# A change to a kernel

A Trainium2 kernel in raw Bass. Each change is traced through the code before it is run; then its result is given, and at the end why.

## The inputs

From the reference program:

~~~python
kernel_name = 'mk_rec_standalone_d1_rec_r8_3c8f42'
~~~

The reference program's inputs, by name, type and shape:

~~~text
r_dense: float32 [2048, 13]
r_sparse_idx: int32 [2048, 26]
L0_rec_emb: float32 [26, 12500, 64]
L0_rec_Wb0: float32 [13, 512]
L0_rec_bb0: float32 [512]
L0_rec_Wb1: float32 [512, 256]
L0_rec_bb1: float32 [256]
L0_rec_Wb2: float32 [256, 64]
L0_rec_bb2: float32 [64]
L0_rec_Wt0: float32 [415, 512]
L0_rec_bt0: float32 [512]
L0_rec_Wt1: float32 [512, 256]
L0_rec_bt1: float32 [256]
L0_rec_Wt2: float32 [256, 1]
L0_rec_bt2: float32 [1]
~~~

## The kernel

This version passes the check below. Parts that the changes do not touch are left out, as marked.

~~~python
from contextlib import ExitStack
import concourse.bass as bass
from concourse import mybir
import numpy as np
ALU = mybir.AluOpType
ACT = mybir.ActivationFunctionType
F32 = mybir.dt.float32
I32 = mybir.dt.int32
U8 = mybir.dt.uint8
P = 128
BATCH = 2048
TABLES = 26
VOCAB = 12500
DIM = 64
DENSE = 13
B0, B1 = 512, 256
T0, T1 = 512, 256
STEP = 2 * P
STEPS = BATCH // STEP
CHUNK = 4 * P
CHUNKS = BATCH // CHUNK
FIRST_CHUNKS = CHUNKS // 2
VECS = TABLES + 1
DSLOT = TABLES
SLOTS = 32
DELTAS = (VECS - 1) // 2
WRAP = VECS + DELTAS
PAIR_TILES = 3
PAIR_ROWS = DELTAS * VECS // PAIR_TILES
D_ROWS = DIM + 1
BOTTOM_LOADS = 7
RUNS = [(t, min(4, TABLES - t)) for t in range(0, TABLES, 4)]
NR = len(RUNS)
FETCHED = TABLES - 1
GATHERED = [min(n, FETCHED - t) for t, n in RUNS]
HEAD = 4
HEAD_COLS = 2 * RUNS[HEAD][0]
STEP_COLS = 2 * FETCHED
ROW_BYTES = 4 * DIM
PARTS = 4
PART = P // PARTS
PACE = 11
# ... lines 43 to 56 stand in the diff
        for i in range(VECS):
            j = (i + delta) % VECS
            hi, lo = max(i, j), min(i, j)
            tile, row = divmod((delta - 1) * VECS + i, PAIR_ROWS)
            order[tile, row] = DIM + hi * (hi - 1) // 2 + lo
    order[PAIR_TILES, 0:DIM] = np.arange(DIM)
    order[PAIR_TILES, DIM] = DIM + DELTAS * VECS
    return order
def build(nc, x, idx, fetch_idx, emb, wb0, bb0, wb1, bb1, wb2, bb2, wt0, wt1, bt1, wt2, bt2, out):
    emb_rows = emb.rearrange("t v d -> (t v) d")
    emb_bytes = emb.rearrange("t v d -> (t v d)").bitcast(U8)
    with ExitStack() as ctx:
        def sb(name, shape, dt=F32):
            return ctx.enter_context(nc.sbuf_tensor(name, shape, dt))
        def ps(name, shape):
            return ctx.enter_context(nc.psum_tensor(name, shape, F32))
        def sem(name):
            return ctx.enter_context(nc.semaphore(name))
        wb0_sb = sb("wb0_sb", [DENSE, B0])
        wb1_sb = sb("wb1_sb", [P, B0 // P, B1])
        wb2_sb = sb("wb2_sb", [P, B1 // P, DIM])
        wt0_sb = sb("wt0_sb", [P, PAIR_TILES + 1, T0])
        wt1_sb = sb("wt1_sb", [P, T0 // P, T1])
        bb0_sb = sb("bb0_sb", [P, B0 // P])
        bb1_sb = sb("bb1_sb", [P, B1 // P])
        bb2_sb = sb("bb2_sb", [DIM, 1])
        bt1_sb = sb("bt1_sb", [1, T1])
        wt2_sb = sb("wt2_sb", [P, T1])
        bt2_sb = sb("bt2_sb", [P, 1])
        ident = sb("ident", [P, P])
        ones = sb("ones", [P, P])
        idx_raw = sb("idx_raw", [P, IDX_COLS], I32)
# ... lines 89 to 94 stand in the diff
        late_fetch_base = sb("late_fetch_base", [2 * PARTS, PART], I32)
        fetched = sb("fetched", [P, STEPS, 2 * DIM])
        x_t = sb("x_t", [DENSE, BATCH])
        hb0 = sb("hb0", [P, B0 // P, CHUNK])
        hb1 = sb("hb1", [P, B1 // P, CHUNK])
        d_all = sb("d_all", [DIM, BATCH])
        d_t = sb("d_t", [D_ROWS, 2, P])
        rows = sb("rows", [P, TABLES, 2 * DIM])
        vecs_st = sb("vecs_st", [P, P, SLOTS])
        vecs_mv = sb("vecs_mv", [P, P, 2, VECS])
        gram_s = [sb(f"gram_s{u}", [P, WRAP * SLOTS]) for u in range(2)]
        feat = sb("feat", [P, 2, DELTAS * VECS])
        feat_t = sb("feat_t", [PAIR_ROWS, 2, PAIR_TILES, P])
        ht0_t = sb("ht0_t", [P, T0 // P, P])
        ht1_w = sb("ht1_w", [P, T1])
        logits = sb("logits", [P, 2 * STEPS])
        probs = sb("probs", [P, 2 * STEPS])
        ps_turn = [ps(f"ps_turn{b}", [P, 4, P]) for b in range(2)]
        ps_gram = ps("ps_gram", [P, 2, 512])
# ... lines 114 to 121 left out
        filled = sem("filled")
        table_ready = sem("table_ready")
        ident_ready = sem("ident_ready")
        pads_ready = sem("pads_ready")
        idx_done = sem("idx_done")
# ... lines 127 to 135 stand in the diff
        fetch_landed = [[sem(f"fetch_landed{h}_{i}") for i in range(STEPS)] for h in range(2)]
        late_fetch_landed = sem("late_fetch_landed")
        late_fetch_base_ready = sem("late_fetch_base_ready")
        fetched_moved = sem("fetched_moved")
# ... lines 140 to 145 left out
        d_placed = sem("d_placed")
        d_copied = sem("d_copied")
        vecs_act = sem("vecs_act")
        vecs_dve = sem("vecs_dve")
# ... lines 150 to 168 left out
        ps_b0 = [ps_gram[:, 0, :], ps_gram[:, 1, :], ps_feat[0][:, :, :].rearrange("p a c -> p (a c)"),
                 ps_feat[1][:, :, :].rearrange("p a c -> p (a c)")]
        ps_b2 = ps_turn[0][0:DIM, :, :].rearrange("p a c -> p (a c)")
# ... lines 172 to 179 left out
        def turned_rows(r):
            first, n = RUNS[r]
            bank = ps_turn[r % 2]
            yield vecs_st[:, :, first:first + n].rearrange("p c t -> p t c"), bank[:, 0:n, :]
            for h in range(2):
                part = slice(DIM * h, DIM * (h + 1))
# ... lines 186 to 204 stand in the diff
                min_val=0, max_val=(TABLES * VOCAB - 1) * ROW_BYTES,
                skip_runtime_bounds_check_because="the indices were clamped to their table on the chip")
            return places
        def landing(i, h, p):
            return fetched[p:p + 1, i, h * DIM:(h + 1) * DIM].bitcast(U8)
        turned_tiles = [bank[0:PAIR_ROWS, 0, :] for bank in (ps_feat[1], ps_turn[0], ps_turn[1])]
        def unrolled_last(k):
            lo, hi = TILE_DELTAS[k:k + 2]
            return (feat[:, 1, lo * VECS:hi * VECS].rearrange("p (e i) -> p e i", e=hi - lo),
                    bass.AP(gram_s[1], SLOTS * (lo + 1), [[WRAP * SLOTS, P], [SLOTS, hi - lo], [SLOTS + 1, VECS]]))
        def keep_pace(engine, part):
            i, n = divmod(PACE * part, STEP_COLS)
            i, r = divmod(i * NR + min(n // 8, NR - 1) - 1, NR)
            if i >= 0:
                engine.wait_ge(rows_landed[r], (i + 1) * (32 * GATHERED[r]))
        def unrolled_pairs(u):
            return (feat[:, u, :].rearrange("p (e i) -> p e i", e=DELTAS),
                    bass.AP(gram_s[u], SLOTS, [[WRAP * SLOTS, P], [SLOTS, DELTAS], [SLOTS + 1, VECS]]))
        block = ctx.enter_context(nc.Block())
        @block.sync
        def _(sp):
            sp.dma_start(idx_raw[:, 0:STEP_COLS], idx[:, 0:STEP_COLS]).then_inc(idx_loaded, 16)
            sp.dma_start(fetch_raw[:, :], fetch_idx).then_inc(fetch_idx_loaded, 16)
            sp.dma_start(idx_raw[:, STEP_COLS:], idx[:, STEP_COLS:]).then_inc(idx_rest_loaded, 16)
            sp.dma_start(wb0_sb[:, :], wb0).then_inc(bottom_loaded, 16)
            sp.dma_start(wb1_sb[:, :, :], wb1.rearrange("(k p) n -> p k n", p=P)).then_inc(bottom_loaded, 16)
            sp.dma_start(wb2_sb[:, :, :], wb2.rearrange("(k p) n -> p k n", p=P)).then_inc(bottom_loaded, 16)
            sp.dma_start(wt0_sb[:, :, :], wt0.rearrange("k p n -> p k n")).then_inc(top_loaded, 16)
            sp.dma_start(wt1_sb[:, :, :], wt1.rearrange("(k p) n -> p k n", p=P)).then_inc(top_loaded, 16)
            sp.wait_ge(fetch_done, 5)
            for i in range(STEPS):
                for q in range(PARTS):
                    keep_pace(sp, i * PARTS + q)
                    places = load_places(mybir.EngineType.SP, 0, q, i)
                    for j in range(PART):
                        sp.dma_start(landing(i, 0, q * PART + j), emb_bytes[bass.ds(places[j], ROW_BYTES)])\
                            .then_inc(fetch_landed[0][i], 16)
            sp.wait_ge(rows_turned, STEPS * NR)
            for jj in range(4):
# ... lines 244 to 274 stand in the diff
                    for r in range(lo, hi):
# ... lines 276 to 297 stand in the diff
                for m in range(B0 // P):
                    nc.tensor.matmul(ps_b0[m], wb0_sb[:, m * P:(m + 1) * P], x_t[:, bass.ds(c * CHUNK, CHUNK)],
                                     start=True, stop=True).then_inc(b0_summed, 1)
            def bottom_12(c, last=False):
                pe.wait_ge(b0_relu, c + 1)
                for m in range(B1 // P):
                    for k in range(B0 // P):
                        summed = nc.tensor.matmul((ps_t0, ps_t1)[m][:, :], wb1_sb[:, k, m * P:(m + 1) * P],
                                                  hb0[:, k, :], start=(k == 0), stop=(k == B0 // P - 1))
                    summed.then_inc(b1_summed, 1)
                if not last:
                    bottom_0(c + 1)
                pe.wait_ge(b1_relu, c + 1)
                for k in range(B1 // P):
                    summed = nc.tensor.matmul(ps_b2, wb2_sb[:, k, :], hb1[:, k, :],
                                              start=(k == 0), stop=(k == B1 // P - 1))
                summed.then_inc(b2_summed, 1)
            def turn(i, r):
                first, n = RUNS[r]
                pe.wait_ge(rows_landed[r], (i + 1) * (32 * GATHERED[r]))
                if r == NR - 1:
                    pe.wait_ge(fetched_moved, i + 1)
                if r >= 2:
                    pe.wait_ge(vecs_dve, i * NR + (r - 1))
# ... lines 322 to 353 stand in the diff
                    pe.wait_ge(d_placed, i + 1)
                else:
                    pe.wait_ge(gram_turned, i * 4 + 2)
                for b in range(2):
                    for g in range(HALF // 2):
                        for v in range(4):
                            c = 64 * u + 16 * v + b * (HALF // 2) + g
                            summed = nc.tensor.matmul(
                                ps_gram[32 * v:32 * v + 32, b, g * 2 * VECS:(g + 1) * 2 * VECS],
                                vecs_st[:, c, :], vecs_mv[:, c, :, :].rearrange("p h t -> p (h t)"),
# ... lines 364 to 399 stand in the diff
                    nc.tensor.matmul(ps_feat[1][:, 2:4, :].rearrange("p a c -> p (a c)"), wt1_sb[:, 0, 0:P], wt1_sb[:, 0, :],
                                     start=True, stop=True)
            def turn_feat_last():
                pe.wait_ge(first_tile_packed, 1)
                nc.tensor.transpose(turned_tiles[0], feat[:, 1, 0:PAIR_ROWS], ident[:, :]).then_inc(first_tile_turned, 1)
                pe.wait_ge(feat_packed, STEPS * 2)
                nc.tensor.transpose(turned_tiles[1], feat[:, 1, PAIR_ROWS:2 * PAIR_ROWS], ident[:, :]).then_inc(feat_turned, 1)
                pe.wait_ge(last_tile_packed, 1)
                nc.tensor.transpose(turned_tiles[2], feat[:, 1, 2 * PAIR_ROWS:], ident[:, :]).then_inc(last_tile_turned, 1)
            def top_0_d_last(m):
                if m % 2 == 0:
                    pe.wait_ge((t0_low, t0_high)[m // 2], STEPS * 2 - 1)
                nc.tensor.matmul(top_0_blocks_last(m // 2)[:, m % 2, :], wt0_sb[0:D_ROWS, PAIR_TILES, m * P:(m + 1) * P],
                                 d_t[:, 1, :], start=(m % 2 == 0), stop=False)
            def top_0_last(k, m):
                last = k == PAIR_TILES - 1
                summed = nc.tensor.matmul(top_0_blocks_last(m // 2)[:, m % 2, :], wt0_sb[0:PAIR_ROWS, k, m * P:(m + 1) * P],
                                          feat_t[:, 1, k, :], start=False, stop=(last and m % 2 == 1))
                if last and m % 2 == 1:
                    summed.then_inc(t0_summed, 1)
            def turn_feat(i, u):
                pe.wait_ge(feat_packed, i * 2 + u + 1)
                for k in range(PAIR_TILES):
                    turned = nc.tensor.transpose(ps_feat[u][0:PAIR_ROWS, k, :],
                                                 feat[:, u, k * PAIR_ROWS:(k + 1) * PAIR_ROWS], ident[:, :])
                turned.then_inc(feat_turned, 1)
            def top_0(i, u, blocks=range(T0 // P)):
                for m in blocks:
                    if m == 0 and u == 0:
                        pe.wait_ge(d_copied, i + 1)
# ... lines 430 to 435 left out
                    for k in range(PAIR_TILES):
                        summed = nc.tensor.matmul(top_0_blocks(u, m // 2)[:, m % 2, :],
                                                  wt0_sb[0:PAIR_ROWS, k, m * P:(m + 1) * P],
                                                  feat_t[:, u, k, :], start=False, stop=(k == PAIR_TILES - 1))
                    if m % 2 == 1:
                        summed.then_inc(t0_summed, 1)
            def top_1_bias(i, u):
                if u == 1:
                    pe.wait_ge(logit_ready, i * 2 + 1)
                nc.tensor.matmul(ps_t1[:, 0:T1], ones[0:1, :], bt1_sb[:, :], start=True, stop=False)
            def top_1_sum(i, u):
                for k in range(T0 // P):
                    if k == 0:
                        pe.wait_ge(t0_low, i * 2 + u + 1)
                    if k == 2:
                        pe.wait_ge(t0_high, i * 2 + u + 1)
                    summed = nc.tensor.matmul(ps_t1[:, 0:T1], ht0_t[:, k, :], wt1_sb[:, k, :],
                                              start=False, stop=(k == T0 // P - 1))
                summed.then_inc(t1_summed, 1)
            def top_1(i, u):
                top_1_bias(i, u)
                top_1_sum(i, u)
# ... lines 458 to 470 left out
            def land(i, turn_run):
# ... lines 472 to 475 left out
                top_1(i - 1, 0)
# ... lines 477 to 479 left out
                top_1(i - 1, 1)
# ... lines 481 to 486 left out
                turn_feat(i, 0)
                turn_feat(i, 1)
            def last_step():
                i = STEPS - 1
# ... lines 491 to 525 stand in the diff
                for m in range(T0 // P):
                    top_0_last(0, m)
                pe.wait_ge(feat_moved, STEPS * 2)
# ... lines 529 to 533 left out
                top_1_sum(i, 1)
# ... lines 535 to 540 left out
            pe.wait_ge(top_loaded, 16 * 5)
            with pe.Fori(1, STEPS - 1) as i:
                step(i)
# ... lines 544 to 560 stand in the diff
                act.wait_ge(rest_turned, 1)
                nc.scalar.activation(*unrolled_last(2), ACT.Copy).then_inc(last_tile_packed, 1)
# ... lines 563 to 575 stand in the diff
            def move_feat(i, u):
                act.wait_ge(feat_turned, i * 2 + u + 1)
                nc.scalar.activation(feat_t[:, u, :, :], ps_feat[u][0:PAIR_ROWS, 0:PAIR_TILES, :],
                                     ACT.Copy).then_inc(feat_moved, 1)
            def relu_top(i, u, blocks=None):
                act.wait_ge(t0_summed, i * 4 + 2 * u + 1)
                nc.scalar.activation(ht0_t[:, 0:2, :], blocks or top_0_blocks(u, 0), ACT.Relu).then_inc(t0_low, 1)
# ... lines 583 to 604 stand in the diff
            act.dma_start(x_t[:, :], x).then_inc(bottom_loaded, 16)
            act.dma_start(bb0_sb[:, :], bb0).then_inc(bottom_loaded, 16)
            act.dma_start(bb1_sb[:, :], bb1).then_inc(bottom_loaded, 16)
# ... lines 608 to 614 left out
            for i in range(STEPS):
                for q in range(PARTS):
                    keep_pace(act, i * PARTS + q)
                    places = load_places(mybir.EngineType.Activation, 1, q, i)
                    for j in range(PART):
                        act.dma_start(landing(i, 1, q * PART + j), emb_bytes[bass.ds(places[j], ROW_BYTES)])\
# ... lines 621 to 629 left out
        def _(dve):
            def bottom_0(c):
                for m in range(B0 // P):
                    dve.wait_ge(b0_summed, c * 4 + m + 1)
                    moved = nc.vector.tensor_scalar(hb0[:, m, :], ps_b0[m], bb0_sb[:, m:m + 1], 0.0, ALU.add, ALU.max)
                moved.then_inc(b0_relu, 1)
            def bottom_12(c, last=False):
                for m in range(B1 // P):
                    dve.wait_ge(b1_summed, c * 2 + m + 1)
                    moved = nc.vector.tensor_scalar(hb1[:, m, :], (ps_t0, ps_t1)[m][:, :], bb1_sb[:, m:m + 1], 0.0,
                                                    ALU.add, ALU.max)
                moved.then_inc(b1_relu, 1)
# ... lines 642 to 644 left out
                nc.vector.tensor_scalar(d_all[:, bass.ds(c * CHUNK, CHUNK)], ps_b2, bb2_sb[:, 0:1], 0.0,
                                        ALU.add, ALU.max).then_inc(d_ready, 1)
            def place_d(i):
                for h in range(2):
                    d = d_all[:, bass.ds(i * STEP + h * P, P)]
                    part = slice(DIM * h, DIM * (h + 1))
                    nc.vector.tensor_copy(vecs_st[part, :, DSLOT], d)
                    placed = nc.vector.tensor_copy(vecs_mv[part, :, h, DSLOT], d)
                placed.then_inc(d_placed, 1)
            def copy_d(i):
                d = d_all[:, bass.ds(i * STEP, STEP)]
                nc.vector.tensor_copy(d_t[0:DIM, :, :].rearrange("d u (c h) -> d u c h", h=2),
                                      d.rearrange("d (h u c) -> d u c h", h=2, u=2)).then_inc(d_copied, 1)
            def move_fetched(i):
                for h in range(2):
                    dve.wait_ge(fetch_landed[h][i], 16 * P)
                dve.wait_ge(rows_turned, i * NR + NR)
                nc.vector.tensor_copy(rows[:, FETCHED, :], fetched[:, i, :]).then_inc(fetched_moved, 1)
            def spread(i, r):
                dve.wait_ge(rows_turned, i * NR + r + 1 + NR)
                for to, source in turned_rows(r):
                    moved = nc.vector.tensor_copy(to, source)
# ... lines 667 to 676 stand in the diff
            def move_feat_last():
                dve.wait_ge(first_tile_turned, 1)
                nc.vector.tensor_copy(feat_t[:, 1, 0, :], turned_tiles[0]).then_inc(first_tile_moved, 1)
                dve.wait_ge(last_tile_turned, 1)
                nc.vector.tensor_copy(feat_t[:, 1, 2, :], turned_tiles[2]).then_inc(last_tile_moved, 1)
            def turn_gram_last():
                dve.wait_ge(gram_summed, STEPS * 2)
                wrapped = gram_s[1][:, VECS * SLOTS:WRAP * SLOTS]
                n = TILE_DELTAS[1]
                nc.vector.transpose(gram_s[1][:, 0:VECS * SLOTS], unit_products(VECS)).then_inc(gram_turned, 1)
                nc.vector.transpose(wrapped[:, 0:n * SLOTS], unit_products(n)).then_inc(gram_turned, 1)
                nc.vector.transpose(wrapped[:, n * SLOTS:], unit_products(DELTAS)[:, n:]).then_inc(rest_turned, 1)
            def turn_gram(i, u):
                dve.wait_ge(gram_summed, i * 2 + u + 1)
                nc.vector.transpose(gram_s[u][:, 0:VECS * SLOTS], unit_products(VECS)).then_inc(gram_turned, 1)
                nc.vector.transpose(gram_s[u][:, VECS * SLOTS:WRAP * SLOTS], unit_products(DELTAS))\
# ... lines 693 to 703 left out
            def relu_high(i, u, blocks=None):
                dve.wait_ge(t0_summed, i * 4 + 2 * u + 2)
                nc.vector.tensor_scalar(ht0_t[:, 2:4, :], blocks or top_0_blocks(u, 1), 0.0, None, ALU.max)\
                    .then_inc(t0_high, 1)
            def logit(i, u):
                dve.wait_ge(t1_summed, i * 2 + u + 1)
                nc.vector.scalar_tensor_tensor(out=ht1_w[:, :], in0=ps_t1[:, 0:T1], scalar=0.0, in1=wt2_sb[:, :],
                                               op0=ALU.max, op1=ALU.mult,
                                               accum_out=logits[:, bass.ds(i * 2 + u, 1)]).then_inc(logit_ready, 1)
# ... lines 713 to 719 left out
            def first_step():
# ... lines 721 to 725 left out
                for c in range(FIRST_CHUNKS, CHUNKS):
                    bottom_12(c, last=(c == CHUNKS - 1))
# ... lines 728 to 730 left out
                spread(0, NR - 1)
                products(0)
            def step(i):
                spread(i, 0)
                place_d(i)
                relu_low(i - 1, 0)
                relu_high(i - 1, 0)
# ... lines 738 to 741 left out
                relu_high(i - 1, 1)
# ... lines 743 to 745 left out
                copy_d(i)
                move_fetched(i)
                spread(i, 5)
                spread(i, 6)
# ... lines 750 to 784 stand in the diff
                nc.vector.tensor_scalar(neg, raw, 0, VOCAB, ALU.is_lt, ALU.mult).then_inc(idx_done, 1)
                dve.wait_ge(idx_done, n * 2 + 1)
                nc.vector.scalar_tensor_tensor(out=raw, in0=raw, scalar=VOCAB - 1, in1=neg,
# ... lines 788 to 794 stand in the diff
                    nc.vector.scalar_tensor_tensor(out=idx_row[:, a:b], in0=idx_raw[:, a:b], scalar=0, in1=idx_base[:, a:b],
                                                   op0=ALU.max, op1=ALU.add).then_inc(idx_ready, 1)
                if n == 0:
                    raw, neg, at = fetch_raw[:, :], fetch_neg[:, :], fetch_at[:, :]
                    dve.wait_ge(fetch_idx_loaded, 16)
                    nc.vector.tensor_scalar(neg, raw, 0, VOCAB, ALU.is_lt, ALU.mult).then_inc(fetch_done, 1)
                    dve.wait_ge(fetch_done, 1)
                    nc.vector.scalar_tensor_tensor(out=raw, in0=raw, scalar=VOCAB - 1, in1=neg,
                                                   op0=ALU.min, op1=ALU.add).then_inc(fetch_done, 1)
                    dve.wait_ge(fetch_done, 2)
                    most = STEPS * PART
                    nc.vector.tensor_scalar(neg[:, 0:most], raw[:, 0:most], 0, FETCHED * VOCAB, ALU.max, ALU.add)\
                        .then_inc(fetch_done, 1)
                    dve.wait_ge(late_fetch_base_ready, 1)
                    nc.vector.scalar_tensor_tensor(out=neg[:, most:], in0=raw[:, most:], scalar=0, in1=late_fetch_base[:, :],
                                                   op0=ALU.max, op1=ALU.add).then_inc(fetch_done, 1)
                    dve.wait_ge(fetch_done, 4)
                    nc.vector.tensor_scalar(at, neg, ROW_BYTES, None, ALU.mult).then_inc(fetch_done, 1)
            nc.vector.memset(vecs_mv[:, :, :, :], 0.0).then_inc(pads_ready, 1)
            nc.vector.memset(vecs_st[:, :, VECS:SLOTS], 0.0).then_inc(pads_ready, 1)
            nc.vector.memset(d_t[DIM:D_ROWS, :, :], 1.0).then_inc(pads_ready, 1)
# ... lines 816 to 826 left out
def kernel(**inputs):
    import concourse.bacc as bacc
    from concourse.bass_utils import run_bass_kernel_spmd as run
    def get(name):
# ... lines 831 to 850 stand in the diff
        "bb0": np.ascontiguousarray(get("L0_rec_bb0").reshape(B0 // P, P).T),
        "wb1": get("L0_rec_Wb1"),
        "bb1": np.ascontiguousarray(get("L0_rec_bb1").reshape(B1 // P, P).T),
        "wb2": get("L0_rec_Wb2"),
        "bb2": get("L0_rec_bb2").reshape(DIM, 1),
        "wt0": wt0_rows[top_row_order()],
        "wt1": get("L0_rec_Wt1"),
        "bt1": get("L0_rec_bt1").reshape(1, T1),
        "wt2": get("L0_rec_Wt2").reshape(T1),
        "bt2": get("L0_rec_bt2").reshape(1),
# ... lines 861 to 864 left out
    out = nc.dram_tensor("out_0", (BATCH,), F32, kind="ExternalOutput").ap()
# ... lines 866 to 868 left out
~~~

## The check

Each version is built for the chip and then run in the instruction-level simulator with its race detector on. The run must end, and the outputs must be finite and agree with the reference within bounds. A version can fail by a data race, a semaphore race, a deadlock, NaN or inf, wrong values, a read of memory that it has not written, or a refusal by the build. The simulator fills memory that was never written with NaN and refuses most reads of bytes that still belong to an earlier tile. The race detector takes semaphore waits and drains, with what follows from them, as order. Queue order serves between TensorE's matmuls and transposes, except in the row-tile case below; on another engine it does not order a compute instruction's write after an earlier compute instruction's read, whatever the distance. It also counts as data races, when nothing orders them, two engines on one PSUM bank and 32-partition quadrant, reads included; two matmuls from different row tiles of one tiling mode into one bank and quadrant; and two Pool instructions in which different Q7 cores both read or both write the same 16 partitions, the cores being counted from each operand's start partition. A wait on an engine's compute instruction covers its earlier compute instructions. Most reads of SBUF or PSUM bytes last written under another tensor's name are refused, padding included.

## Change 1, to the kernel above

~~~diff
--- before.py
+++ after.py
@@ -43,14 +43,17 @@
 HALF = 16
 LATE = 4 * HEAD
 LATE_N = 8
-LATE_TILES = LATE_N // 4
-QUARTERS = 4
+CHUNKED = 4
+CHUNK_C = 64 // CHUNKED
+COPIED_L, COPIED_H = 2, 0
+PAIRED_RUNS = NR - 1
+LAST_RUNS = [(0, r) for r in range(NR)] + [(1, r) for r in range(LATE // 4)]
+LAST_NR = len(LAST_RUNS)
+LAST_COLS = (STEPS - 1) * STEP_COLS
+LAST_TABLE_COLS = LAST_COLS + 8 * PAIRED_RUNS
+LATE_COLS = LAST_TABLE_COLS + 2
+IDX_COLS = LATE_COLS + 2 * CHUNKED
 TILE_DELTAS = (0, (PAIR_ROWS + VECS - 1) // VECS, (2 * PAIR_ROWS + VECS - 1) // VECS, DELTAS)
-COPIED_Q, COPIED_K = 2, 0
-LATE_RUNS = [(q, k) for q in range(QUARTERS) for k in range(LATE_TILES)]
-LAST_RUNS = [(0, r) for r in range(NR)] + [(1, NR - 1)] + [(1, r) for r in range(HEAD)]
-LAST_NR = len(LAST_RUNS)
-IDX_COLS = STEPS * STEP_COLS + QUARTERS * LATE_TILES
 def top_row_order():
     order = np.full((PAIR_TILES + 1, P), DIM + DELTAS * VECS + 1, np.int64)
     for delta in range(1, DELTAS + 1):
@@ -89,6 +92,8 @@
         idx_neg = sb("idx_neg", [P, IDX_COLS], I32)
         idx_base = sb("idx_base", [P, IDX_COLS], I32)
         idx_row = sb("idx_row", [P, IDX_COLS], I32)
+        late_tables = sb("late_tables", [P, 32], I32)
+        late_tables_t = sb("late_tables_t", [P, 32], I32)
         fetch_raw = sb("fetch_raw", [2 * PARTS, (STEPS + 1) * PART], I32)
         fetch_neg = sb("fetch_neg", [2 * PARTS, (STEPS + 1) * PART], I32)
         fetch_at = sb("fetch_at", [2 * PARTS, (STEPS + 1) * PART], I32)
@@ -127,9 +132,11 @@
         idx_ready = sem("idx_ready")
         gathers_begun = sem("gathers_begun")
         rows_landed = [sem(f"rows_landed{r}") for r in range(NR)]
-        rows_landed_last = [[sem(f"rows_landed_last{h}_{r}") for r in range(NR)] for h in range(2)]
-        late_landed = [sem(f"late_landed{n}") for n in range(len(LATE_RUNS))]
-        late_base_ready = sem("late_base_ready")
+        rows_landed_last = [[sem(f"rows_landed_last{u}_{r}") for r in range(NR)] for u in range(2)]
+        late_landed = [sem(f"late_landed{n}") for n in range(CHUNKED)]
+        last_base_ready = sem("last_base_ready")
+        late_tables_ready = sem("late_tables_ready")
+        late_tables_turned = sem("late_tables_turned")
         rows_turned = sem("rows_turned")
         fetch_idx_loaded = sem("fetch_idx_loaded")
         fetch_done = sem("fetch_done")
@@ -186,19 +193,29 @@
                 yield vecs_mv[part, :, h, first:first + n].rearrange("p c t -> p t c"), bank[part, 0:n, :]
         def unit_products(n):
             return ps_gram[:, :, 0:HALF * VECS].rearrange("p b (c v) -> p v b c", v=VECS)[:, 0:n]
-        def turned_half(k):
-            h, r = LAST_RUNS[k]
-            first, n = RUNS[r]
-            part = slice(DIM * h, DIM * (h + 1))
-            return vecs_st[part, :, first:first + n].rearrange("p c t -> p t c"), ps_turn[k % 2][part, 0:n, :]
-        def late_rows(q, k):
-            return rows[:, LATE + LATE_TILES * q + k, :]
+        def turned_last(k):
+            u, r = LAST_RUNS[k]
+            if r == NR - 1:
+                yield from turned_rows(r)
+                return
+            cs, ts = slice(64 * u, 64 * (u + 1)), slice(4 * r, 4 * r + 4)
+            bank = ps_turn[k % 2][:, 0:2, :].rearrange("p j (t c) -> p (j t) c", t=2)
+            yield vecs_st[:, cs, ts].rearrange("p c t -> p t c"), bank
+            for h in range(2):
+                part = slice(DIM * h, DIM * (h + 1))
+                yield vecs_mv[part, cs, h, ts].rearrange("p c t -> p t c"), bank[part]
+        def late_rows(l):
+            return rows[:, LATE + 1 + 2 * l, :]
         def turned_late(l):
-            q, k = LATE_RUNS[l]
-            u, g = q // 2, 8 * (q % 2)
-            to = vecs_st[DIM:2 * DIM, :, LATE + 4 * k:LATE + 4 * (k + 1)].rearrange("p (u v g) t -> p u g t v", u=2, v=4)
-            return (to[:, u, g:g + 8].rearrange("p g t v -> p t v g"),
-                    ps_turn[(LAST_NR + l) % 2][DIM:2 * DIM, 0, :].rearrange("p (t v g) -> p t v g", t=4, v=4))
+            b, gh = divmod(l, 2)
+            def of_chunk(vecs):
+                return vecs.rearrange("p (v b e g) t -> p b e t v g", v=4, b=2, e=2)[:, b, gh]
+            bank = ps_turn[(LAST_NR + l) % 2][:, 0, :].rearrange("p (t v g) -> p t v g", t=LATE_N, v=4)
+            ts = slice(LATE, LATE + LATE_N)
+            yield of_chunk(vecs_st[:, 64:, ts]), bank
+            for h in range(2):
+                part = slice(DIM * h, DIM * (h + 1))
+                yield of_chunk(vecs_mv[part, 64:, h, ts]), bank[part]
         def load_places(engine, h, q, i):
             _, places = nc.values_load_multi_w_load_instructions(
                 fetch_at[h * PARTS + q:h * PARTS + q + 1, i * PART:(i + 1) * PART], engines=(engine,),
@@ -244,31 +261,38 @@
                 places = load_places(mybir.EngineType.SP, 0, jj, STEPS)
                 for j in range(PART):
                     p = jj * PART + j
-                    sp.dma_start(late_rows(COPIED_Q, COPIED_K)[p:p + 1, DIM:].bitcast(U8),
+                    sp.dma_start(late_rows(COPIED_L)[p:p + 1, COPIED_H * DIM:(COPIED_H + 1) * DIM].bitcast(U8),
                                  emb_bytes[bass.ds(places[j], ROW_BYTES)]).then_inc(late_fetch_landed, 16)
             sp.wait_ge(probs_ready, 1)
             sp.dma_start(out.rearrange("(p n) -> p n", p=P), probs[:, :]).then_inc(out_stored, 16)
             sp.wait_ge(out_stored, 16)
         @block.gpsimd
         def _(pool):
-            nc.gpsimd.iota(idx_base[:, 0:STEPS * STEP_COLS], [[0, STEPS], [VOCAB, FETCHED], [0, 2]], base=0,
+            nc.gpsimd.iota(idx_base[:, 0:LAST_COLS], [[0, STEPS - 1], [VOCAB, FETCHED], [0, 2]], base=0,
                            channel_multiplier=0).then_inc(base_ready, 1)
             pool.wait_ge(filled, 1)
             nc.gpsimd.affine_select(out=ident[:, :], in_=ones[:, :], pattern=[[-1, P]], compare_op=ALU.is_equal,
                                     fill=0.0, base=0, channel_multiplier=1).then_inc(ident_ready, 1)
-            nc.gpsimd.iota(late_fetch_base[:, :], [[0, PART]], base=(LATE + 4 * COPIED_K) * VOCAB,
-                           channel_multiplier=VOCAB).then_inc(late_fetch_base_ready, 1)
+            nc.gpsimd.iota(late_fetch_base[:, :], [[VOCAB, 2], [0, CHUNK_C]], base=LATE * VOCAB,
+                           channel_multiplier=2 * VOCAB).then_inc(late_fetch_base_ready, 1)
+            for n in range(2):
+                nc.gpsimd.iota(idx_base[64 * n:64 * (n + 1), LAST_COLS:LAST_TABLE_COLS], [[2 * VOCAB, 2 * PAIRED_RUNS], [0, 4]],
+                               base=n * VOCAB, channel_multiplier=0).then_inc(last_base_ready, 1)
             pool.sem_inc(rows_turned, NR)
             parts = ((0, HEAD // 2), (HEAD // 2, HEAD), (HEAD, NR))
             def begin(i, lo, hi):
                 pool.wait_ge(idx_ready, 3 if i else 1 + (lo >= HEAD))
                 pool.wait_ge(rows_turned, i * NR + hi)
                 pool.sem_inc(gathers_begun, 1)
-            def gather(i, t, h, landed):
-                c = i * STEP_COLS + 2 * t + h
-                nc.gpsimd.indirect_dma_start(
-                    rows[:, t, h * DIM:(h + 1) * DIM], None, emb_rows,
-                    bass.IndirectOffsetOnAxis(idx_row[:, c:c + 1], 0)).then_inc(landed, 16)
+            def gather(c, to, landed):
+                nc.gpsimd.indirect_dma_start(to, None, emb_rows,
+                                             bass.IndirectOffsetOnAxis(idx_row[:, c:c + 1], 0)).then_inc(landed, 16)
+            def half(slot, h):
+                return rows[:, slot, h * DIM:(h + 1) * DIM]
+            def gather_pairs(u, r):
+                for j in (2 * r, 2 * r + 1):
+                    for h in range(2):
+                        gather(LAST_COLS + 4 * j + 2 * u + h, half(2 * j + u, h), rows_landed_last[u][r])
             for i in range(STEPS - 1):
                 for lo, hi in parts:
                     begin(i, lo, hi)
@@ -276,22 +300,19 @@
                         first = RUNS[r][0]
                         for t in range(first, first + GATHERED[r]):
                             for h in range(2):
-                                gather(i, t, h, rows_landed[r])
+                                gather(i * STEP_COLS + 2 * t + h, half(t, h), rows_landed[r])
             for lo, hi in parts:
                 begin(STEPS - 1, lo, hi)
-                for r in range(lo, hi):
-                    first = RUNS[r][0]
-                    for t in range(first, first + GATHERED[r]):
-                        gather(STEPS - 1, t, 0, rows_landed_last[0][r])
-            for h, r in LAST_RUNS[NR:]:
-                first = RUNS[r][0]
-                for t in range(first, first + GATHERED[r]):
-                    gather(STEPS - 1, t, h, rows_landed_last[h][r])
-            for l, (q, k) in enumerate(LATE_RUNS):
-                if (q, k) != (COPIED_Q, COPIED_K):
-                    c = STEPS * STEP_COLS + k * QUARTERS + q
-                    nc.gpsimd.indirect_dma_start(late_rows(q, k)[:, DIM:], None, emb_rows,
-                                                 bass.IndirectOffsetOnAxis(idx_row[:, c:c + 1], 0)).then_inc(late_landed[l], 16)
+                for r in range(lo, min(hi, PAIRED_RUNS)):
+                    gather_pairs(0, r)
+            for h in range(2):
+                gather(LAST_TABLE_COLS + h, half(FETCHED - 1, h), rows_landed_last[0][NR - 1])
+            for r in range(LATE // 4):
+                gather_pairs(1, r)
+            for l in range(CHUNKED):
+                for h in range(2):
+                    if (l, h) != (COPIED_L, COPIED_H):
+                        gather(LATE_COLS + 2 * l + h, late_rows(l)[:, h * DIM:(h + 1) * DIM], late_landed[l])
         @block.tensor
         def _(pe):
             def bottom_0(c):
@@ -322,32 +343,31 @@
                 for j in range(n):
                     turned = nc.tensor.transpose(ps_turn[r % 2][:, j, :], rows[:, first + j, :], ident[:, :])
                 turned.then_inc(rows_turned, 1)
+            def wait_spread(k):
+                pe.wait_ge(vecs_act, k + 1)
+                pe.wait_ge(vecs_dve, (STEPS - 1) * NR + k + 1)
             def turn_last(k):
-                h, r = LAST_RUNS[k]
-                first, n = RUNS[r]
-                pe.wait_ge(rows_landed_last[h][r], 16 * GATHERED[r])
+                u, r = LAST_RUNS[k]
                 if r == NR - 1:
+                    pe.wait_ge(rows_landed_last[u][r], 32)
                     pe.wait_ge(fetched_moved, STEPS)
-                if k >= 2 and k % 2 == 0:
-                    pe.wait_ge(vecs_act, k // 2)
-                if k >= 2 and k % 2 == 1:
-                    pe.wait_ge(vecs_dve, (STEPS - 1) * NR + k // 2)
-                cols = DIM * (h + 1)
-                for j in range(n):
-                    turned = nc.tensor.transpose(ps_turn[k % 2][0:cols, j, :], rows[:, first + j, 0:cols], ident[:, :])
+                else:
+                    pe.wait_ge(rows_landed_last[u][r], 64)
+                if k >= 2:
+                    wait_spread(k - 2)
+                for j in range(2):
+                    slot = FETCHED - 1 + j if r == NR - 1 else 4 * r + 2 * j + u
+                    turned = nc.tensor.transpose(ps_turn[k % 2][:, j, :], rows[:, slot, :], ident[:, :])
                 turned.then_inc(rows_turned, 1)
             def turn_late(l):
-                q, tile = LATE_RUNS[l]
                 k = LAST_NR + l
-                if (q, tile) == (COPIED_Q, COPIED_K):
+                if l == COPIED_L:
+                    pe.wait_ge(late_landed[l], 16)
                     pe.wait_ge(late_fetch_landed, 16 * P)
                 else:
-                    pe.wait_ge(late_landed[l], 16)
-                if k % 2 == 0:
-                    pe.wait_ge(vecs_act, k // 2)
-                else:
-                    pe.wait_ge(vecs_dve, (STEPS - 1) * NR + k // 2)
-                nc.tensor.transpose(ps_turn[k % 2][:, 0, :], late_rows(q, tile), ident[:, :]).then_inc(rows_turned, 1)
+                    pe.wait_ge(late_landed[l], 32)
+                wait_spread(k - 2)
+                nc.tensor.transpose(ps_turn[k % 2][:, 0, :], late_rows(l), ident[:, :]).then_inc(rows_turned, 1)
             def gram(i, u):
                 if u == 0:
                     pe.wait_ge(vecs_dve, (i + 1) * NR)
@@ -364,36 +384,28 @@
                                 start=True, stop=True)
                 summed.then_inc(gram_summed, 1)
             def gram_last():
-                i = STEPS - 1
-                pe.wait_ge(vecs_act, (NR + 1) // 2)
-                pe.wait_ge(vecs_dve, i * NR + NR // 2)
+                wait_spread(NR - 1)
                 pe.wait_ge(d_placed, STEPS)
-                for u in range(2):
-                    for g in range(HALF):
-                        for v in range(4):
-                            c = 64 * u + 16 * v + g
-                            summed = nc.tensor.matmul(
-                                ps_gram[32 * v:32 * v + 32, u, g * VECS:(g + 1) * VECS],
-                                vecs_st[0:DIM, c, :], vecs_st[0:DIM, c, 0:VECS],
-                                start=True, stop=True, tile_position=(0, 32 * v))
+                for b in range(2):
+                    for g in range(HALF // 2):
+                        summed = gram_of(0, b, g)
                 summed.then_inc(gram_summed, 1)
-            def gram_quarter(q, lo=0, hi=8):
-                if q == 0:
+            def gram_of(u, b, g):
+                for v in range(4):
+                    c = 64 * u + 16 * v + b * (HALF // 2) + g
+                    summed = nc.tensor.matmul(
+                        ps_gram[32 * v:32 * v + 32, b, g * 2 * VECS:(g + 1) * 2 * VECS],
+                        vecs_st[:, c, :], vecs_mv[:, c, :, :].rearrange("p h t -> p (h t)"),
+                        start=True, stop=True)
+                return summed
+            def gram_chunk(l):
+                if l == 0:
                     pe.wait_ge(gram_turned, (STEPS - 1) * 4 + 2)
-                if lo == 0:
-                    done = LAST_NR + LATE_TILES * (q + 1)
-                    pe.wait_ge(vecs_act, (done + 1) // 2)
-                    pe.wait_ge(vecs_dve, (STEPS - 1) * NR + done // 2)
-                part = slice(DIM, 2 * DIM)
-                u = q // 2
-                for g in range(8 * (q % 2) + lo, 8 * (q % 2) + hi):
-                    for v in range(4):
-                        c = 64 * u + 16 * v + g
-                        summed = nc.tensor.matmul(
-                            ps_gram[32 * v:32 * v + 32, u, g * VECS:(g + 1) * VECS],
-                            vecs_st[part, c, :], vecs_st[part, c, 0:VECS],
-                            start=True, stop=True, tile_position=(DIM, 32 * v))
-                if q == QUARTERS - 1:
+                wait_spread(LAST_NR + l)
+                b, gh = divmod(l, 2)
+                for g in range(4 * gh, 4 * gh + 4):
+                    summed = gram_of(1, b, g)
+                if l == CHUNKED - 1:
                     summed.then_inc(gram_summed, 1)
             def stay_busy(n):
                 for _ in range(n):
@@ -491,35 +503,31 @@
                 land(i, turn_last)
                 gram_last()
                 turn_last(7)
-                turn_last(8)
                 turn_feat(i, 0)
                 top_0(i, 0, blocks=range(0, 2))
-                turn_last(9)
+                turn_last(8)
                 top_0(i, 0, blocks=range(2, 4))
-                top_1_bias(i, 0)
-                turn_last(10)
-                top_1_sum(i, 0)
+                top_1(i, 0)
                 for m in range(T0 // P):
                     top_0_d_last(m)
-                turn_last(11)
+                turn_last(9)
+                stay_busy(6)
+                turn_last(10)
                 top_1_bias(i, 1)
                 turn_late(0)
+                stay_busy(2)
+                gram_chunk(0)
+                stay_busy(2)
                 turn_late(1)
+                stay_busy(2)
+                gram_chunk(1)
+                turn_late(2)
+                stay_busy(2)
+                gram_chunk(2)
                 stay_busy(1)
-                gram_quarter(0)
-                stay_busy(1)
-                turn_late(2)
                 turn_late(3)
                 stay_busy(1)
-                gram_quarter(1)
-                turn_late(4)
-                turn_late(5)
-                stay_busy(1)
-                turn_late(6)
-                gram_quarter(2, 0, 4)
-                turn_late(7)
-                gram_quarter(2, 4, 8)
-                gram_quarter(3)
+                gram_chunk(3)
                 stay_busy(4)
                 turn_feat_last()
                 pe.wait_ge(first_tile_moved, 1)
@@ -544,17 +552,14 @@
             last_step()
         @block.scalar
         def _(act):
-            def place_d_last():
-                for h in range(2):
-                    placed = nc.scalar.activation(vecs_st[DIM * h:DIM * (h + 1), :, DSLOT],
-                                                  d_all[:, bass.ds((STEPS - 1) * STEP + h * P, P)], ACT.Copy)
-                placed.then_inc(d_placed, 1)
             def spread_last(k):
                 act.wait_ge(rows_turned, STEPS * NR + k + 1)
-                nc.scalar.activation(*turned_half(k), ACT.Copy).then_inc(vecs_act, 1)
+                to, source = next(turned_last(k))
+                nc.scalar.activation(to, source, ACT.Copy).then_inc(vecs_act, 1)
             def spread_late(l):
                 act.wait_ge(rows_turned, STEPS * NR + LAST_NR + l + 1)
-                nc.scalar.activation(*turned_late(l), ACT.Copy).then_inc(vecs_act, 1)
+                to, source = next(turned_late(l))
+                nc.scalar.activation(to, source, ACT.Copy).then_inc(vecs_act, 1)
             def pack_last():
                 act.wait_ge(gram_turned, STEPS * 4)
                 nc.scalar.activation(*unrolled_last(0), ACT.Copy).then_inc(first_tile_packed, 1)
@@ -563,13 +568,6 @@
             def move_feat_last():
                 act.wait_ge(feat_turned, STEPS * 2)
                 nc.scalar.activation(feat_t[:, 1, 1, :], turned_tiles[1], ACT.Copy).then_inc(feat_moved, 1)
-            def copy_d_last():
-                d = d_all[:, bass.ds((STEPS - 1) * STEP, STEP)]
-                for h in range(2):
-                    copied = nc.scalar.activation(
-                        d_t[0:DIM, h, :].rearrange("d (v u g) -> d v u g", v=4, u=2),
-                        d[:, h * P:(h + 1) * P].rearrange("d (u v g) -> d v u g", u=2, v=4), ACT.Copy)
-                copied.then_inc(d_copied, 1)
             def pack(i, u):
                 act.wait_ge(gram_turned, i * 4 + 2 * u + 2)
                 nc.scalar.activation(*unrolled_pairs(u), ACT.Copy).then_inc(feat_packed, 1)
@@ -583,22 +581,23 @@
             def last_step():
                 i = STEPS - 1
                 spread_last(0)
-                place_d_last()
                 relu_top(i - 1, 0)
+                spread_last(1)
                 spread_last(2)
                 relu_top(i - 1, 1)
+                spread_last(3)
                 spread_last(4)
-                copy_d_last()
+                spread_last(5)
                 spread_last(6)
                 pack(i, 0)
+                spread_last(7)
                 move_feat(i, 0)
+                relu_top(i, 0)
                 spread_last(8)
-                relu_top(i, 0)
+                spread_last(9)
                 spread_last(10)
-                spread_late(0)
-                spread_late(2)
-                spread_late(4)
-                spread_late(6)
+                for l in range(CHUNKED):
+                    spread_late(l)
                 pack_last()
                 move_feat_last()
                 relu_top(i, 1, top_0_blocks_last(0))
@@ -667,10 +666,14 @@
                 moved.then_inc(vecs_dve, 1)
             def spread_last(k):
                 dve.wait_ge(rows_turned, STEPS * NR + k + 1)
-                nc.vector.tensor_copy(*turned_half(k)).then_inc(vecs_dve, 1)
+                for to, source in list(turned_last(k))[1:]:
+                    moved = nc.vector.tensor_copy(to, source)
+                moved.then_inc(vecs_dve, 1)
             def spread_late(l):
                 dve.wait_ge(rows_turned, STEPS * NR + LAST_NR + l + 1)
-                nc.vector.tensor_copy(*turned_late(l)).then_inc(vecs_dve, 1)
+                for to, source in list(turned_late(l))[1:]:
+                    moved = nc.vector.tensor_copy(to, source)
+                moved.then_inc(vecs_dve, 1)
             def pack_last():
                 dve.wait_ge(rest_turned, 1)
                 nc.vector.tensor_copy(*unrolled_last(1)).then_inc(feat_packed, 1)
@@ -750,35 +753,44 @@
                 products(i)
             def last_step():
                 i = STEPS - 1
+                spread_last(0)
+                place_d(i)
+                relu_high(i - 1, 0)
                 spread_last(1)
-                relu_high(i - 1, 0)
+                spread_last(2)
                 logit(i - 1, 0)
+                relu_high(i - 1, 1)
                 spread_last(3)
-                relu_high(i - 1, 1)
+                spread_last(4)
                 logit(i - 1, 1)
+                copy_d(i)
                 move_fetched(i)
                 spread_last(5)
+                spread_last(6)
                 turn_gram(i, 0)
                 spread_last(7)
-                spread_last(9)
+                spread_last(8)
                 relu_high(i, 0)
                 logit(i, 0)
-                spread_last(11)
-                spread_late(1)
-                spread_late(3)
-                spread_late(5)
-                spread_late(7)
+                spread_last(9)
+                spread_last(10)
+                for l in range(CHUNKED):
+                    spread_late(l)
                 turn_gram_last()
                 pack_last()
                 move_feat_last()
                 relu_high(i, 1, top_0_blocks_last(1))
                 logit(i, 1)
             nc.vector.memset(ones[:, :], 1.0).then_inc(filled, 1)
-            for jj in range(4):
-                for k in range(LATE_TILES):
-                    c = STEPS * STEP_COLS + k * QUARTERS
-                    nc.vector.memset(idx_base[32 * jj:32 * (jj + 1), c:c + QUARTERS], (LATE + 4 * k + jj) * VOCAB)\
-                        .then_inc(late_base_ready, 1)
+            for n in range(4):
+                for jj in range(2):
+                    nc.vector.memset(late_tables[32 * n:32 * (n + 1), CHUNK_C * jj:CHUNK_C * (jj + 1)],
+                                     (LATE + 2 * n + jj) * VOCAB).then_inc(late_tables_ready, 1)
+            nc.vector.memset(idx_base[:, LAST_TABLE_COLS:LATE_COLS], (FETCHED - 1) * VOCAB).then_inc(last_base_ready, 1)
+            dve.wait_ge(late_tables_ready, 8)
+            nc.vector.transpose(late_tables_t[:, :], late_tables[:, :]).then_inc(late_tables_turned, 1)
+            dve.wait_ge(late_tables_turned, 1)
+            nc.vector.tensor_copy(idx_base[:, LATE_COLS:], late_tables_t[:, 0:2 * CHUNKED]).then_inc(last_base_ready, 1)
             for n, (lo, hi) in enumerate(((0, STEP_COLS), (STEP_COLS, IDX_COLS))):
                 raw, neg = idx_raw[:, lo:hi], idx_neg[:, lo:hi]
                 dve.wait_ge((idx_loaded, idx_rest_loaded)[n], 16)
@@ -788,7 +800,7 @@
                                                op0=ALU.min, op1=ALU.add).then_inc(idx_done, 1)
                 dve.wait_ge(idx_done, n * 2 + 2)
                 if n == 1:
-                    dve.wait_ge(late_base_ready, 4 * LATE_TILES)
+                    dve.wait_ge(last_base_ready, 4)
                 if n == 0:
                     dve.wait_ge(base_ready, 1)
                 for a, b in ((lo, HEAD_COLS), (HEAD_COLS, hi)) if n == 0 else ((lo, hi),):
@@ -831,20 +843,18 @@
         return np.ascontiguousarray(inputs[name])
     wt0_rows = np.concatenate([get("L0_rec_Wt0"), get("L0_rec_bt0").reshape(1, T0),
                                np.zeros((1, T0), np.float32)])
-    def by_step(a, axes, last_axes):
-        most = a.reshape(4, 16, 2, STEPS, 2, -1).transpose(axes)
-        last = a.reshape(4, 2, 16, STEPS, 2, -1).transpose(last_axes)
-        at = axes.index(3)
-        return np.concatenate([most.take(range(STEPS - 1), at), last.take([STEPS - 1], at)], at)
-    idx = by_step(get("r_sparse_idx"), (4, 0, 1, 3, 5, 2), (1, 0, 2, 3, 5, 4)).reshape(P, STEPS, TABLES, 2)
-    late_idx = idx[:, STEPS - 1, LATE:LATE + LATE_N, 1].reshape(2, 4, 2, 8, LATE_TILES, 4)
-    late_idx = late_idx.transpose(5, 1, 3, 4, 0, 2).reshape(P, QUARTERS * LATE_TILES)
+    def by_step(a, axes):
+        return a.reshape(4, 16, 2, STEPS, 2, -1).transpose(axes)
+    idx = by_step(get("r_sparse_idx"), (4, 0, 1, 3, 5, 2)).reshape(P, STEPS, TABLES, 2)
+    last = idx[:, STEPS - 1]
+    pair_idx = last[:, 0:FETCHED - 1].reshape(2, 64, 2 * PAIRED_RUNS, 2, 2).transpose(3, 1, 2, 0, 4).reshape(P, -1)
+    late_idx = last[64:, LATE:LATE + LATE_N].reshape(4, 2, 2, 4, LATE_N, 2).transpose(4, 0, 3, 1, 2, 5).reshape(P, -1)
     fetch_idx = idx[:, :, FETCHED, :].reshape(PARTS, PART, STEPS, 2).transpose(3, 0, 2, 1).reshape(2 * PARTS, STEPS * PART)
     late_fetch_idx = np.zeros((2 * PARTS, PART), np.int32)
-    late_fetch_idx[0:4] = late_idx[:, COPIED_K * QUARTERS + COPIED_Q].reshape(4, PART)
+    late_fetch_idx[0:4] = late_idx[:, 2 * COPIED_L + COPIED_H].reshape(4, PART)
     arrays = {
-        "x": by_step(get("r_dense"), (5, 3, 2, 4, 0, 1), (5, 3, 4, 1, 0, 2)).reshape(DENSE, BATCH),
-        "idx": np.concatenate([np.ascontiguousarray(idx[:, :, 0:FETCHED, :]).reshape(P, STEPS * STEP_COLS), late_idx], 1),
+        "x": np.ascontiguousarray(by_step(get("r_dense"), (5, 3, 2, 4, 0, 1))).reshape(DENSE, BATCH),
+        "idx": np.concatenate([idx[:, 0:STEPS - 1, 0:FETCHED].reshape(P, LAST_COLS), pair_idx, last[:, FETCHED - 1], late_idx], 1),
         "fetch_idx": np.concatenate([fetch_idx, late_fetch_idx], 1),
         "emb": get("L0_rec_emb"),
         "wb0": get("L0_rec_Wb0"),
~~~

### Trace

1. Hunks in order.
- Constants: CHUNK_C=16, PAIRED_RUNS=6, LAST_NR=7+4=11, LAST_COLS=350, LAST_TABLE_COLS=398, LATE_COLS=400, IDX_COLS=408; LATE=16.
- New SBUF tensors `late_tables`, `late_tables_t` [128,32] I32.
- Semaphores: four `late_landed`; `last_base_ready`, `late_tables_ready`, `late_tables_turned`.
- `turned_last` and `turned_late` become generators of three (to, source) pairs, all sourced from one `ps_turn` bank; `late_rows(l)` is slot 17+2l.
- SP: the late fetch lands in slot 21, columns 0:64.
- Pool: new iotas into `idx_base` and `late_fetch_base`; `gather_pairs`; late gathers.
- PE: `wait_spread`, `turn_last`, `turn_late`, `gram_last`, `gram_of`, `gram_chunk`, new `last_step` order.
- ACT: `place_d_last` and `copy_d_last` removed; every `spread_last(k)` and `spread_late(l)` runs the first pair.
- DVE: every `spread_last(k)` and `spread_late(l)` runs pairs two and three; `place_d`, `copy_d` added; memsets, a transpose and a copy fill `idx_base`.
- Host: new index layout.

2. Setup, which runs first. Is every column of `idx_base` written before `dve.wait_ge(last_base_ready, 4)` passes? The first iota covers 7×25×2=350 columns. Two iotas cover 350:398, pattern 12×4=48 columns, on partitions 0:64 and 64:128. The memset covers 398:400 and the copy 400:408. `last_base_ready` gets 2 from Pool and 2 from DVE, total 4, so only all four meet the wait. The first iota is covered by `dve.wait_ge(base_ready, 1)` at n=0.

3. The two half-partition iotas on Pool. Do different Q7 cores write the same 16 partitions? The n=0 iota writes partitions 0–63 with cores 0–3. The n=1 iota starts at partition 64, so counted from its start, cores 0–3 write partitions 64–127. Between these two the partitions are disjoint. The first iota, `idx_base[:, 0:LAST_COLS]`, writes partitions 64–127 with cores 4–7, at other columns. Is it ordered before the n=1 iota? `pool.wait_ge(filled, 1)` waits on a DVE memset, not on that iota, and no Pool wait on `base_ready` is printed between them. `affine_select` also writes partitions 64–127 of `ident` with cores 4–7, with no wait on `ident_ready` before the iotas. By the check's wording on different cores writing the same 16 partitions, this pair can be reported as a data race, although the bytes are disjoint. The suspicion stays open as a possible race.

4. `late_tables`. Eight memsets of [32,16] fill all 128×32 elements; `dve.wait_ge(late_tables_ready, 8)` orders the transpose, and `late_tables_turned` orders the copy. The DVE transpose works in 32×32 blocks, so `late_tables_t[32n+a, b]` = `late_tables[32n+b, a]` = (16+2n+a//16)·VOCAB. Partition p gets table 16+p//16, matching `(t v g)` with t=8, v=4, g=4. Values peak at 23×12500, below 2^24, so they are exact.

5. Semaphore counts on the gathers. `gather_pairs(u, r)` issues 2×2 gathers, 64 in all, and `turn_last` waits for 64. Run 6 gets two gathers, wait 32. `late_landed[l]` gets 32, except l=2 which gets 16 plus `late_fetch_landed` at 16×128. Each wait equals the full count. Slots: u=0 uses even slots 0–22, u=1 uses odd slots 1–15, late rows use 17, 19, 21, 23, table 24 uses slot 24. No slot is written twice in the last step. `begin(7, 4, 7)` waits for `rows_turned` ≥ 56, after all step-6 turns, which frees every slot for the later gathers; SP waits for the same 56.

6. `rows_turned` starts at 7 from `pool.sem_inc`; seven steps add 49, giving 56. `turn_last(k)` brings it to 57+k and `turn_late(l)` to 68+l. Both ACT and DVE wait for `STEPS * NR + k + 1` = 57+k and 68+l. The counts agree.

7. Readers of `ps_turn[k % 2]`. Before the change ACT took even k and DVE took odd k, so each engine kept to its own bank. Now both take every k. For k=0, PE writes `ps_turn[0][:, 0:2, :]` and increments `rows_turned` to 57. `ps_turn[0]` is [128, 4, 128] fp32, 2 KiB per partition, one bank.
- ACT: `act.wait_ge(rows_turned, 57)`, then `nc.scalar.activation(to, source, ACT.Copy)` with `source = bank`, all 128 partitions, quadrants 0–3.
- DVE: `dve.wait_ge(rows_turned, 57)`, then `tensor_copy` from `bank[0:64]` (quadrants 0–1) and `bank[64:128]` (quadrants 2–3).
Does anything order the two readers? DVE's `spread_last` holds no wait on `vecs_act`, and ACT's holds none on `vecs_dve`. `wait_spread` is executed by PE alone, so before turn k+2 it orders both reads before the next write and not against each other. Could an indirect chain exist at k=0? A wait by DVE covering ACT's `spread_last(0)` would have to come before DVE's own `spread_last(0)`, the first call of its `last_step`; `vecs_act` is waited on only by PE from `turn_last(2)`, which itself needs DVE's `spread_last(0)`. The reverse chain fails the same way. The Trainium skill, page "PSUM — Partial Sum Buffer", states that two engines on one bank and quadrant at once raise a collision error, a ScalarE read against a VectorE read included. The check counts it likewise. This is a data race.

8. Middle and last trips. k=6 uses `turned_rows(6)`: ACT reads `ps_turn[0][:, 0:2, :]`, DVE reads its two halves, both after 63. k=10 repeats on `ps_turn[0]` after 67. `spread_late(3)` reads `ps_turn[(11+3)%2]` = `ps_turn[0]` after 71, on both engines, with nothing between them. The conflict recurs on each trip where no unrelated wait happens to separate the engines.

9. Deadlock. `wait_spread(k)` needs `vecs_act` k+1 and `vecs_dve` 49+k+1; each engine increments once per k, 15 in all, and `gram_chunk(3)` needs 15 and 64. PE's `turn_last(8)` follows `turn_feat(i, 0)`, needing ACT's `pack(i, 0)`, which stands before `spread_last(7)`. ACT's `relu_top(i, 0)` precedes `spread_last(8)` and needs only the first `top_0` half. DVE's `spread_last(8)` precedes `relu_high(i, 0)`, and PE issues `turn_last(8)` before `top_1`. These chains resolve. The order inside `land` is partly left out and is not traced.

10. `gram_of` has the operand shapes of `gram`: output 32 partitions × 54 columns, up to 432 columns per bank. `vecs_mv` off-halves stay zero from the memset. `place_d(7)` and `copy_d(7)` sit at the positions they hold in `step`, after a wait on `rows_turned` that follows earlier PE work in queue order. `gram_chunk(0)` overwrites `ps_gram` after `gram_turned` ≥ 30. The new SBUF is 256 bytes plus nothing in `idx_*`, which stay at 408 columns.

11. Weighing. No build refusal shows in the printed lines. The Pool iota pair of step 3 is a possible data race met early. The ACT and DVE reads of `ps_turn[0]` at `spread_last(0)` are unordered on every schedule, on all four quadrants, and come before any wrong value from the new index layout could be judged. The version is expected to fail by a data race, a PSUM bank conflict.

Verdict before the run: it fails with a data race (chance of passing: 4 in 100).

### Result

The version failed with a data race.

~~~text
RaceCondition: Serialization hazard (Pool instruction with Q7 core 4 writing SBUF partitions 64-79 then Pool instruction with Q7 core 0 writing SBUF partitions 64-79): the earlier instruction is Pool instruction #7 and engine Pool is only synchronized with Pool instructions through #4 when the current instruction issues; two Q7 cores both reading, or both writing, the same 16 SBUF partitions at the same time can corrupt data and hang the Pool engine (seen on trn2 hardware). Make the Pool engine wait for the earlier instruction's completion before it issues the current one.
Earlier instruction:
I-3592 :  PL TensorScalarAffineSelect wait:S[filled]>=1 out=[dt.float32@ident_set:[[128, 128], [1, 128]]] in=[R[Pool_zero], dt.float32@ones_set:[[128, 128], [1, 128]]] base=0 pattern=[[-1, 128]] channel_multiplier=1 compare_op=AluOpType.is_equal fill_value=nan  update:S[ident_ready]++1
Current instruction:
I-3595 :  PL Iota out=[dt.int32@idx_base_set+26462:[[408, 64], [1, 48]]] pattern=[[25000, 12], [0, 4]] base=12500 channel_multiplier=0  update:S[last_base_ready]++1
~~~

## Trying a fix

Step 3 found it: Pool #7, the `ident` select, writes partitions 64-79 with core 4; the iota with base 12500 uses core 0, while Pool is synchronized only through #4. A wait on `ident_ready` must come first. Step 7's unordered `ps_turn` readers need `vecs_act` waits too.

~~~diff
--- before.py
+++ after.py
@@ -276,4 +276,5 @@
             nc.gpsimd.iota(late_fetch_base[:, :], [[VOCAB, 2], [0, CHUNK_C]], base=LATE * VOCAB,
                            channel_multiplier=2 * VOCAB).then_inc(late_fetch_base_ready, 1)
+            pool.wait_ge(ident_ready, 1)
             for n in range(2):
                 nc.gpsimd.iota(idx_base[64 * n:64 * (n + 1), LAST_COLS:LAST_TABLE_COLS], [[2 * VOCAB, 2 * PAIRED_RUNS], [0, 4]],
@@ -667,4 +668,5 @@
             def spread_last(k):
                 dve.wait_ge(rows_turned, STEPS * NR + k + 1)
+                dve.wait_ge(vecs_act, k + 1)
                 for to, source in list(turned_last(k))[1:]:
                     moved = nc.vector.tensor_copy(to, source)
@@ -672,4 +674,5 @@
             def spread_late(l):
                 dve.wait_ge(rows_turned, STEPS * NR + LAST_NR + l + 1)
+                dve.wait_ge(vecs_act, LAST_NR + l + 1)
                 for to, source in list(turned_late(l))[1:]:
                     moved = nc.vector.tensor_copy(to, source)
~~~

The `ident_ready` wait covers the select and the first iota; `late_fetch_base` touches only partitions 0-7. The `vecs_act` counts k+1 and 11+l+1 put each DVE read after the ACT read of that bank. The new risk is deadlock: DVE's eighth spread now needs `relu_top(i, 0)`, whose `top_0` blocks come before `turn_last(8)`, so it resolves. The left-out part of `land` and the new index layout remain uncertain. Chance of passing: 77 in 100.

The patched version passed the check.

The run confirms the three waits together; none was tested alone, so it does not prove that the `vecs_act` waits were needed, and the patched version was not run on a chip. By the code they cure both unordered pairs and keep the change whole. They give up the overlap of ACT's and DVE's reads of one turned bank. The forecast's "DVE's eighth spread" is wrong: `spread_last(8)` is the ninth, since k starts at 0.

## Why change 1 failed

The rule comes from the check and the message: two Pool instructions in which different Q7 cores both read or both write the same 16 partitions need a Pool wait or an explicit drain between them, disjoint bytes or not. Before the change each setup output that Pool wrote started at partition 0, so cores and partitions coincided. The Trainium skill, "GPSIMD Engine Reference", confirms that consecutive Pool instructions do not order the cores; the message reports corruption and hangs seen on trn2.

The trace in hindsight. Step 3 named the reported pair, `affine_select` against the n=1 iota, but left it as "a possible race"; step 11 rested on the `ps_turn` conflict of step 7, which the failing run never reached. The result settles step 3: with no Pool wait the hazard is real and met first. Step 7's fault stands by the code, though no run reported it; the patched version orders those reads.

Step 4 holds. The one miss is the forecast in step 11, which names a PSUM bank conflict where the report is the Pool pair. Step 9 left the order inside `land` untraced, as it says; the patched version ended its run, so the waits added there closed no cycle.

To carry over. When a change adds a Pool compute instruction, count the Q7 cores from the start partition of each operand. Where it and another Pool instruction both read or both write the same 16 partitions with different cores, in any tensors, look for a Pool wait or an explicit drain between them that covers the earlier one. Such a hazard in the setup is met before a fault in the last step.
